# A change to a kernel

A Trainium2 kernel in raw Bass. Each change is traced through the code before it is run; then its result is given, and at the end why.

## The inputs

From the reference program:

~~~python
kernel_name = 'mk_xattn_seq_d4_seqx_r8_43d06f'
~~~

The reference program's inputs, by name, type and shape:

~~~text
x: float32 [32, 64, 256]
ctx_2048: float32 [32, 64, 256]
mask_Bx1xSxS2_ff0: float32 [32, 1, 64, 64]
mask_1x1xSxS2_fc1: float32 [1, 1, 64, 64]
mask_Bx1xSxS2_ff1: float32 [32, 1, 64, 64]
L0_xattn_ln1_scale: float32 [256]
L0_xattn_ln1_offset: float32 [256]
L0_xattn_wq1: float32 [256, 2048]
L0_xattn_bq1: float32 [2048]
L0_xattn_wk1: float32 [256, 2048]
L0_xattn_bk1: float32 [2048]
L0_xattn_wv1: float32 [256, 2048]
L0_xattn_bv1: float32 [2048]
L0_xattn_wo1: float32 [2048, 256]
L0_xattn_bo1: float32 [256]
L0_xattn_bias_k1: float32 [1, 1, 16, 128]
L0_xattn_bias_v1: float32 [1, 1, 16, 128]
L0_xattn_ln2_scale: float32 [256]
L0_xattn_ln2_offset: float32 [256]
L0_xattn_wq2: float32 [256, 2048]
L0_xattn_bq2: float32 [2048]
L0_xattn_wk2: float32 [256, 2048]
L0_xattn_bk2: float32 [2048]
L0_xattn_wv2: float32 [256, 2048]
L0_xattn_bv2: float32 [2048]
L0_xattn_wo2: float32 [2048, 256]
L0_xattn_bo2: float32 [256]
L0_xattn_bias_k2: float32 [1, 1, 16, 128]
L0_xattn_bias_v2: float32 [1, 1, 16, 128]
L0_xattn_ln_mlp_scale: float32 [256]
L0_xattn_ln_mlp_offset: float32 [256]
L0_xattn_w_fc1: float32 [256, 1024]
L0_xattn_b_fc1: float32 [1024]
L0_xattn_w_fc2: float32 [1024, 256]
L0_xattn_b_fc2: float32 [256]
L1_xattn_Wq: float32 [256, 256]
L1_xattn_bq: float32 [256]
L1_xattn_Wk: float32 [256, 64]
L1_xattn_bk: float32 [64]
L1_xattn_Wv: float32 [256, 64]
L1_xattn_bv: float32 [64]
L1_xattn_Wo: float32 [256, 256]
L1_xattn_bo: float32 [256]
L1_xattn_gamma: float32 [256]
L1_xattn_beta: float32 [256]
L2_xattn_Wn: float32 [64, 64]
L2_xattn_bn: float32 [64]
L2_xattn_Wm: float32 [64, 64]
L2_xattn_bm: float32 [64]
L2_xattn_Wl: float32 [64, 64]
L2_xattn_bl: float32 [64]
L2_xattn_Wo: float32 [64, 64]
L2_xattn_bo: float32 [64]
L3_xattn_ln1_s: float32 [256]
L3_xattn_ln1_b: float32 [256]
L3_xattn_w_qkv: float32 [256, 768]
L3_xattn_b_qkv: float32 [768]
L3_xattn_w_ao: float32 [256, 256]
L3_xattn_b_ao: float32 [256]
L3_xattn_ln2_s: float32 [256]
L3_xattn_ln2_b: float32 [256]
L3_xattn_w_q: float32 [256, 256]
L3_xattn_b_q: float32 [256]
L3_xattn_w_kv: float32 [256, 512]
L3_xattn_b_kv: float32 [512]
L3_xattn_w_co: float32 [256, 256]
L3_xattn_b_co: float32 [256]
L3_xattn_ln3_s: float32 [256]
L3_xattn_ln3_b: float32 [256]
L3_xattn_w1: float32 [256, 1024]
L3_xattn_b1: float32 [1024]
L3_xattn_w2: float32 [1024, 256]
L3_xattn_b2: float32 [256]
~~~

## The kernel

This version passes the check below. Parts that the changes do not touch are left out, as marked.

~~~python
from contextlib import ExitStack
import numpy as np
import concourse.bass as bass
from concourse import mybir
F32 = mybir.dt.float32
F32R = mybir.dt.float32r
ALU = mybir.AluOpType
ACT = mybir.ActivationFunctionType
AX = mybir.AxisListType.X
P = 128
BATCH, SEQ, D = 32, 64, 256
TOK = BATCH * SEQ
# ... lines 13 to 18 left out
class Chip:
    def __init__(self, nc, inputs, stack):
        self.nc, self.inputs, self.stack = nc, inputs, stack
# ... lines 22 to 36 left out
    def ps(self, name, shape, stack):
        return stack.enter_context(self.nc.psum_tensor(name, shape, F32))
# ... lines 39 to 66 left out
def keep_warm(chip, pe, bank, count):
    for _ in range(count):
        pe.transpose(bank[:, 0:P], chip.ident[:], chip.ident[:])
def columns(vector):
    return vector.rearrange("(c p) -> p c", p=P)
def load(chip):
    nc, I = chip.nc, chip.inputs
    with ExitStack() as stack:
        rows = chip.sb("ctx_rows", [P, NT, D], F32, stack)
        turned = [chip.ps(f"ctx_turned{g}", [P, CH, GN], stack) for g in range(NG)]
# ... lines 77 to 139 left out
def turn_input(chip, tag, scale=None, offset=None, beside=None):
# ... lines 141 to 143 left out
    with ExitStack() as stack:
# ... lines 145 to 153 left out
        turned = [chip.ps(f"{tag}_turned{b}", [P, CH, GN], stack) for b in range(TB)]
        idle_ps = chip.ps(f"{tag}_idle_ps", [P, P], stack)
# ... lines 156 to 158 left out
        with nc.Block() as block:
# ... lines 160 to 175 left out
            def _(pe):
# ... lines 177 to 188 left out
                for done in range(CH * 2, CH * NG):
                    pe.wait_ge(whole_done if norm else hi_done, done)
                    keep_warm(chip, pe, idle_ps, 10 if norm else 6)
# ... lines 192 to 236 left out
def wide_attention(chip, tag, n):
# ... lines 238 to 249 left out
    with ExitStack() as keep:
# ... lines 251 to 270 left out
        with ExitStack() as stack:
# ... lines 272 to 274 left out
            cols_ps = chip.ps(f"{tag}_cols_ps", [P, 5, H], stack)
# ... lines 276 to 316 left out
        with ExitStack() as stack:
# ... lines 318 to 332 left out
            q_ps, k_ps, v_ps, s_ps, t_ps, c_ps = (
                chip.ps(f"{tag}_{x}_ps", [P, GN], stack) for x in ("q", "k", "v", "s", "t", "c"))
            o_ps = chip.ps(f"{tag}_o_ps", [P, GT, D], stack)
# ... lines 336 to 364 left out
            with nc.Block() as block:
# ... lines 366 to 379 left out
                def _(pool):
# ... lines 381 to 388 left out
                    def slots(i, j, this, mid, prev):
                        n = i * ITEMS + j
                        if j < HP and not prev:
# ... lines 392 to 402 left out
                        if prev and j == 2:
# ... lines 404 to 410 left out
                def _(pe):
                    def slots(i, j, this, mid, prev):
# ... lines 413 to 428 left out
                        if not mid and this:
# ... lines 430 to 432 left out
                        if prev:
# ... lines 434 to 438 left out
                        if prev and not mid:
# ... lines 440 to 444 left out
                        if this:
# ... lines 446 to 448 left out
                        if prev:
# ... lines 450 to 456 left out
                        if this:
                            project(1)
                        if this:
# ... lines 460 to 471 left out
                        if prev and not mid:
# ... lines 473 to 480 left out
                        if prev and p == HP - 1:
# ... lines 482 to 490 left out
                        if this:
# ... lines 492 to 503 left out
                        if prev and p == 0:
# ... lines 505 to 508 left out
                def _(act):
# ... lines 510 to 516 left out
                    def slots(i, j, this, mid, prev):
                        n = i * ITEMS + j
                        p = j % HP
                        if j < HP and not prev:
# ... lines 521 to 523 left out
                        if prev:
# ... lines 525 to 530 left out
                        if this:
                            act.wait_ge(q_made, n + 1)
                            act.activation(q[:], q_ps[:], ACT.Identity, bias=head_bias[p][:, 0:1]).then_inc(q_done, 1)
                        if prev:
# ... lines 535 to 539 left out
                        if this:
# ... lines 541 to 545 left out
                        if prev and j == 2:
                            act.wait_ge(raw_o_in, i * 32 + 32)
                            act.activation(wo[0][:], raw_o[:], ACT.Copy).then_inc(wo_hi_done, 1)
                        if this:
# ... lines 550 to 554 left out
                def _(dve):
# ... lines 556 to 558 left out
                    def slots(i, j, this, mid, prev):
# ... lines 560 to 575 left out
                        if prev:
                            dve.wait_ge(c_hi, n - 1)
                            dve.tensor_tensor(c[p][1][:], c_ps[:], c[p][0][:].bitcast(F32), ALU.subtract).then_inc(c_lo, 1)
                        if mid:
# ... lines 580 to 590 left out
                            if not this:
                                learned.then_inc(learned_done, 1)
                        if mid and not prev:
# ... lines 594 to 598 left out
                        if prev and not mid:
                            dve.wait_ge(learned_turned, 1)
                            dve.tensor_copy(weights_t[:].rearrange("p g q -> p (g q)"), q_ps[:]).then_inc(learned_taken, 1)
                        if prev and not mid:
# ... lines 603 to 611 left out
                        if prev and p == HP - 1:
# ... lines 613 to 623 left out
def dense_mlp(chip, tag, scale, offset, w1, b1, w2, b2, function):
# ... lines 625 to 627 left out
    with ExitStack() as stack:
# ... lines 629 to 638 left out
        with ExitStack() as before:
            b1_ps = chip.ps(f"{tag}_b1_ps", [P, FC], before)
# ... lines 641 to 662 left out
        hidden_ps = [chip.ps(f"{tag}_hidden_ps{b}", [P, GN], stack) for b in range(2)]
        out_ps = chip.ps(f"{tag}_out_ps", [P, GT, 512], stack)
        b2_added, hidden_made, hidden_done, hi_done, lo_done, used, out_free = (
            sem(s) for s in ("b2_added", "hidden_made", "hidden_done", "hi_done", "lo_done", "used", "out_free"))
        with nc.Block() as block:
# ... lines 668 to 673 left out
            def _(pe):
# ... lines 675 to 683 left out
                def group(g, more):
                    for f in range(FC):
# ... lines 686 to 694 left out
                        for t in range(GT):
                            tok = slice(t * P, (t + 1) * P)
                            last = product(pe, out_ps[:, t, 0:D], hidden_hi[f % 2][:, tok], hidden_lo[f % 2][:, tok],
# ... lines 698 to 726 left out
            def _(dve):
# ... lines 728 to 739 left out
                def output(g):
                    dve.wait_ge(used, g * FC + FC)
                    rows = chip.x[:, g * GT:(g + 1) * GT, :] if isinstance(g, int) else chip.x[:, bass.ds(g * GT, GT), :]
                    dve.tensor_tensor(rows, out_ps[:, :, 0:D], rows, ALU.add).then_inc(out_free, 1)
# ... lines 744 to 762 left out
def narrow_attention(chip, tag, heads, kv_heads, norm, q_in, k_in, v_in, out_in, source, mask, multiply, score_scale):
# ... lines 764 to 777 left out
    SC = CT * UT
# ... lines 779 to 794 left out
    with ExitStack() as keep:
# ... lines 796 to 809 left out
        with ExitStack() as stack:
# ... lines 811 to 817 left out
            cols_ps = chip.ps(f"{tag}_cols_ps", [P, NV], stack)
# ... lines 819 to 832 left out
                sp.dma_start(bo_row[:], out_in[1].rearrange("(a n) -> a n", a=1).to_broadcast([P, D])).then_inc(bo_in, 16)
                sp.wait_ge(mask_in, 32 if mask_tiles == 1 else 16)
                sp.wait_ge(bo_in, 16)
            def gpsimd(pool):
                pool.memset(head_pick[:], 1.0)
                pool.memset(side_mask[:], 1.0).then_inc(masks_made, 1)
                pool.wait_ge(masks_made, 1)
                pool.affine_select(out=head_pick[:], in_=head_pick[:], compare_op=ALU.is_ge, fill=0.0, base=0,
                                   pattern=[[-HALF, 2], [-HD, PER]], channel_multiplier=1).then_inc(masks_made, 1)
                pool.wait_ge(masks_made, 2)
                pool.affine_select(out=head_pick[:], in_=head_pick[:], compare_op=ALU.is_ge, fill=0.0, base=HD - 1,
                                   pattern=[[HALF, 2], [HD, PER]], channel_multiplier=-1).then_inc(masks_made, 1)
                side = side_mask[:].rearrange("p (m j) d -> p m j d", j=2)
                pool.affine_select(out=side, in_=side, compare_op=ALU.is_ge, fill=0.0, base=0,
                                   pattern=[[0, kv_heads // 2], [-SEQ, 2], [0, HD]], channel_multiplier=1).then_inc(masks_made, 1)
                pool.wait_ge(masks_made, 4)
                pool.affine_select(out=side, in_=side, compare_op=ALU.is_ge, fill=0.0, base=SEQ - 1,
                                   pattern=[[0, kv_heads // 2], [SEQ, 2], [0, HD]], channel_multiplier=-1).then_inc(masks_made, 1)
                pool.wait_ge(masks_made, 5)
                pool.tensor_tensor(head_mask[:], head_pick[:, 0, :], head_pick[:, 1, :], ALU.add)
                for b in range(2):
                    pool.memset(q[b][:], 0.0)
                    pool.tensor_copy(vb[b][:, :, :, HD], side_mask[:, :, 0].rearrange("p (a h) -> p a h", a=1)
                                     .to_broadcast([P, UT * HB, kv_heads]))
            def tensor(pe):
                pe.wait_ge(bias_spread, 1)
                for i in range(NV):
                    last = pe.matmul(cols_ps[:, i:i + 1], bias_rows[0:1, i, :], chip.one[0:1, 0:1], start=True, stop=True)
                last.then_inc(bias_turned, 1)
            def scalar(act):
                act.wait_ge(raw_in, 64)
                for i, (w_, src) in enumerate(((wv, raw_v), (wo, raw_o), (wq, set_q), (wk, set_k))):
                    if i == 2 and GROUPS > 1:
                        act.wait_ge(ordered_done, 1)
                    act.activation(w_[0][:], src[:], ACT.Copy).then_inc(w_hi_done, 1)
            def vector(dve):
                dve.wait_ge(raw_in, 64)
                dve.wait_ge(bias_in, 48)
                if GROUPS == 1:
                    dve.tensor_copy(bias_rows[:, BQ:BV, :].rearrange("p c f -> p (c f)"), bias_in_rows[:, 0:D + VC])
                else:
                    for c in range(CH):
                        dve.tensor_copy(ordered(set_q[:, c, :]), by_set(raw_q[:, c, :]))
                    dve.tensor_copy(ordered(bias_rows[:, BQ:BK, :].rearrange("p c f -> p (c f)")), by_set(bias_in_rows[:, 0:D]))
                    for side in range(2):
                        half = slice(side * HALF, (side + 1) * HALF)
                        dve.tensor_copy(bias_rows[:, BK, half], bias_in_rows[:, D:D + VC])
                        last = dve.tensor_copy(set_k[:, :, half], raw_k[:])
                    last.then_inc(ordered_done, 1)
                value_bias = bias_in_rows[:, D + VC:D + 2 * VC]
                if GROUPS == 1:
                    last = dve.tensor_copy(bias_rows[:, BV:NV, :].rearrange("p c f -> p (c f)"), value_bias)
                else:
                    last = dve.tensor_copy(bias_rows[:, BV:NV, :].rearrange("p c (k g f) -> p (c k) g f", g=GROUPS, f=HD),
                                           value_bias.rearrange("p (k a f) -> p k a f", a=1, f=HD)
                                           .to_broadcast([1, kv_heads, GROUPS, HD]))
                last.then_inc(bias_spread, 1)
                if multiply:
                    dve.wait_ge(mask_in, 32 if mask_tiles == 1 else 16)
                    dve.tensor_scalar(mask_bias[:], masks[:], -1.0, 10000.0, ALU.add, ALU.mult).then_inc(mask_ready, 1)
                    dve.wait_ge(mask_ready, 1)
                    dve.tensor_scalar(masks[:], masks[:], score_scale, None, ALU.mult)
                if GROUPS > 1:
                    dve.wait_ge(ordered_done, 1)
                for i, (w_, src) in enumerate(((wv, raw_v), (wo, raw_o), (wq, set_q), (wk, set_k))):
                    dve.wait_ge(w_hi_done, i + 1)
                    dve.tensor_tensor(w_[1][:], src[:], w_[0][:].bitcast(F32), ALU.subtract).then_inc(w_lo_done, 1)
                dve.wait_ge(bias_turned, 1)
                dve.tensor_copy(bias_cols[:], cols_ps[:]).then_inc(bias_ready, 1)
            turn_input(chip, f"{tag}h", *norm, beside=dict(sync=sync, gpsimd=gpsimd, tensor=tensor, scalar=scalar, vector=vector))
        stack = keep
        kc = sb("kc", [P, 2, KB * UT, SEQ])
        kb = [sb(f"kb{b}", [P, 2, KB * UT, PER, SEQ]) for b in range(2)]
        score = [sb(f"score{b}", [P, CHUNK, SEQ]) for b in range(2)]
        top = [sb(f"top{b}", [P, CHUNK]) for b in range(2)]
        weight_t = [sb(f"weight_t{b}", [P, CHUNK // 2, P]) for b in range(2)]
        inverse = sb("inverse", [P, heads])
        rows = sb("rows", [P, D])
        o_t = split("o_t", [P, CH, P])
        proj_ps = [chip.ps(f"{tag}_proj_ps{b}", [P, 512], stack) for b in range(2)]
        score_ps = [chip.ps(f"{tag}_score_ps{b}", [P, CHUNK, SEQ], stack) for b in range(2)]
        attn_ps = chip.ps(f"{tag}_attn_ps", [P, 512], stack)
        out_ps = chip.ps(f"{tag}_out_ps", [P, 2, D], stack)
        bo_added = sem("bo_added")
        proj_made, q_taken, k_taken, v_taken, kb_made, scores_made, masked, biased, top_done, shifted, exp_done = (
            sem(s) for s in ("proj_made", "q_taken", "k_taken", "v_taken", "kb_made", "scores_made", "masked", "biased", "top_done", "shifted", "exp_done"))
        turned, turned_taken, attn_made, inverse_done, rows_done, rows_turned, o_hi_done, o_lo_done, out_made, out_added = (
            sem(s) for s in ("turned", "turned_taken", "attn_made", "inverse_done", "rows_done", "rows_turned", "o_hi_done", "o_lo_done", "out_made", "out_added"))
        stage = [split(f"stage{b}", [P, CH, UT * HB * P]) for b in range(2)]
        staged_hi, staged_lo = sem("staged_hi"), sem("staged_lo")
        FILL = ([([Q_STEP], [K_STEP]), ([V_STEP], [V_STEP + 1])] if SC == 2 else
                [([Q_STEP], []), ([K_STEP], []), ([V_STEP], []), ([V_STEP + 1], [])])
        LAG = 1 if SC == 2 else 2
        SPREAD = (SC // 2, SC - 1)
        def units(engine, slot):
            slot(0, 0, True, False, False)
            slot(1, 1, True, True, False)
            with engine.Fori(0, UNITS // 2 - 1) as i:
                for j in (2, 3):
                    slot(i * 2 + j, j, True, True, True)
            slot(UNITS, UNITS, False, True, True)
            slot(UNITS + 1, UNITS + 1, False, False, True)
        def steps(n, mid, prev):
            for s in range(SC):
                def exists(k):
                    return mid if s >= k else prev
                end = s - LAG - 1
                ended = n * UT - UT + end // CT if exists(LAG + 1) and end % CT == CT - 1 else None
                yield s, n * SC - SC + s, exists(1), exists(LAG), ended
        def token_range(n):
            return bass.ds(n * UN, UN) if not isinstance(n, int) else slice(n * UN, (n + 1) * UN)
        with nc.Block() as block:
            @block.gpsimd
            def _(pool):
                pool.tensor_tensor(chip.x[:], chip.x[:], bo_row[:].rearrange("p (a n) -> p a n", a=1)
                                   .to_broadcast([P, NT, D]), ALU.add).then_inc(bo_added, 1)
                def spread_keys(n, u, r):
                    pool.wait_ge(k_taken, n + 1)
                    pool.tensor_tensor(kb[u][:, r, :, :, :],
                                       kc[:, r, :, :].rearrange("p t (a k) -> p t a k", a=1).to_broadcast([P, KB * UT, PER, SEQ]),
                                       head_mask[:].rearrange("p (a h b) -> p a h b", a=1, b=1).to_broadcast([P, KB * UT, PER, SEQ]),
                                       ALU.mult).then_inc(kb_made, 1)
                def slot(n, j, this, mid, prev):
                    u = j % 2
                    for s, m, last, lagged, ended in steps(n, mid, prev):
                        if this and s == SPREAD[0]:
                            spread_keys(n, u, 0)
                        if mid:
                            score_ = score[s % 2]
                            if multiply:
                                mb = mask_bias[:, 0:1, :] if mask_tiles == 1 else mask_bias[:, bass.ds((n - 1) * UT + s // CT, 1), :]
                                pool.wait_ge(masked, m + 1)
                                pool.tensor_tensor(score_[:], score_[:], mb.to_broadcast([P, CHUNK, SEQ]),
                                                   ALU.add).then_inc(biased, 1)
                        if this and s == SPREAD[1]:
                            spread_keys(n, u, 1)
                        if mid:
                            pool.wait_ge(top_done, m + 1)
                            pool.tensor_tensor(score_[:], score_[:], top[s % 2][:].rearrange("p (h a) -> p h a", a=1)
                                               .to_broadcast([P, CHUNK, SEQ]), ALU.subtract).then_inc(shifted, 1)
                units(pool, slot)
            @block.tensor
            def _(pe):
                def project(n, u, s):
                    tokens = token_range(n)
                    out = proj_ps[s % 2]
                    if s == 0 and (not isinstance(n, int) or n > 0):
                        pe.wait_ge(v_taken, n * UT)
                    if s == V_STEP:
                        pe.wait_ge(staged_hi, n + 1)
                        pe.wait_ge(staged_lo, n + 1)
                    if s >= V_STEP:
                        pe.wait_ge(q_taken if s == V_STEP else k_taken, n + 1)
                    if s < V_STEP:
                        src, w_ = (chip_h, wq) if s == Q_STEP else (source, wk)
                        for x in range(QB if s == Q_STEP else KB):
                            feats = slice(x * P, (x + 1) * P)
                            for c in range(CH):
                                last = product(pe, out[:, x * UN:(x + 1) * UN], w_[0][:, c, feats], w_[1][:, c, feats],
                                               src[0][:, c, tokens], src[1][:, c, tokens], start=c == 0, stop=c == CH - 1)
                    else:
                        t = s - V_STEP
                        for b in range(HB):
                            for c in range(CH):
                                both = [stage[u][x][:, c, (t * HB + b) * P:(t * HB + b + 1) * P] for x in range(2)]
                                last = product(pe, out[:, b * VC:(b + 1) * VC], both[0], both[1], wv[0][:, c, :], wv[1][:, c, :],
                                               start=c == 0, stop=c == CH - 1)
                    last.then_inc(proj_made, 1)
                def scores(n, v, s, m):
                    t, part = s // CT, s % CT
                    if s == 0:
                        pe.wait_ge(kb_made, n * 2)
                        pe.wait_ge(q_taken, n)
                    if not isinstance(m, int) or m >= 2:
                        pe.wait_ge(turned_taken, m - 1)
                    flat = score_ps[s % 2][:].rearrange("p h k -> p (h k)")
                    for x in range(2 * CB):
                        block, r = part * CB + x // 2, x % 2
                        last = pe.matmul(flat[:, x * PER * SEQ:(x + 1) * PER * SEQ], q[v][:, block * 2 + r, t, :],
                                         kb[v][:, r, block % KB * UT + t, :, :].rearrange("p h k -> p (h k)"),
                                         start=True, stop=True)
                    last.then_inc(scores_made, 1)
                def turn(m, b):
                    pe.wait_ge(exp_done, m + 1)
                    flat = score[b][:].rearrange("p h k -> p (h k)")
                    out = score_ps[b][:].rearrange("p h k -> p (h k)")
                    for x in range(CHUNK // 2):
                        last = pe.transpose(out[:, x * P:(x + 1) * P], flat[:, x * P:(x + 1) * P], chip.ident[:])
                    last.then_inc(turned, 1)
                def attend(n, m, s, values):
                    tile, t, part = n * UT - UT + s // CT, s // CT % UT, s % CT
                    pe.wait_ge(turned_taken, m + 1)
                    if s == 0:
                        pe.wait_ge(v_taken, n * UT)
                    if part == 0 and (not isinstance(tile, int) or tile > 0):
                        pe.wait_ge(rows_done, tile)
                    for x in range(CHUNK // 2):
                        product_, pair = x // (PER // 2), x % (PER // 2)
                        block, r = part * CB + product_ // 2, product_ % 2
                        for b in range(HB):
                            set_ = block * 2 + (b ^ r)
                            head = set_ * PER + 2 * pair
                            value, col = (head if GROUPS == 1 else 2 * pair), head * HW
                            last = pe.matmul(attn_ps[b * SEQ:(b + 1) * SEQ, col:col + 2 * HW],
                                             weight_t[s % 2][:, x, b * SEQ:(b + 1) * SEQ],
                                             values[:, t * HB + b, value:value + 2, :].rearrange("p h w -> p (h w)"),
                                             start=True, stop=True)
                    last.then_inc(attn_made, 1)
                def turn_rows(tile):
                    pe.wait_ge(rows_done, tile + 1)
                    if not isinstance(tile, int) or tile > 0:
                        pe.wait_ge(out_added, tile)
                    for c in range(CH):
                        last = pe.transpose(out_ps[:, 0, c * P:(c + 1) * P], rows[:, c * P:(c + 1) * P], chip.ident[:])
                    last.then_inc(rows_turned, 1)
                def output(tile):
                    pe.wait_ge(o_hi_done, tile + 1)
                    pe.wait_ge(o_lo_done, tile + 1)
                    for c in range(CH):
                        last = product(pe, out_ps[:, 1, :], o_t[0][:, c, :], o_t[1][:, c, :], wo[0][:, c, :], wo[1][:, c, :],
                                       start=c == 0, stop=c == CH - 1)
                    last.then_inc(out_made, 1)
                def slot(n, j, this, mid, prev):
                    u, v = j % 2, (j - 1) % 2
                    for s, m, last, lagged, ended in steps(n, mid, prev):
                        if mid:
                            scores(n, v, s, m)
                        if ended is not None:
                            turn_rows(ended)
                        if this:
                            for x in FILL[s][0]:
                                project(n, u, x)
                        if last:
                            turn(m - 1, (s - 1) % 2)
                        if lagged and LAG > 1:
                            attend(n, m - LAG, s - LAG, vb[v] if s >= LAG else vb[u])
                        if ended is not None:
                            output(ended)
                        if this:
                            for x in FILL[s][1]:
# ... lines 1073 to 1078 stand in the diff
                def slot(n, j, this, mid, prev):
                    u = j % 2
                    def take(s):
                        if s >= V_STEP:
                            return
                        act.wait_ge(proj_made, n * STEPS + s + 1)
                        if s == K_STEP and mid:
                            act.wait_ge(kb_made, n * 2)
                        for x in range(QB if s == Q_STEP else KB):
                            part = proj_ps[s % 2][:, x * UN:(x + 1) * UN].rearrange("p (t b k) -> p t b k", b=HB, k=SEQ)
                            for r in range(2):
                                for b in range(HB):
                                    half, seq = slice(b * HALF, (b + 1) * HALF), b ^ r
                                    if s == Q_STEP:
                                        out, i = q[u][half, x * 2 + r, :, seq * SEQ:(seq + 1) * SEQ], BQ + x
                                    else:
                                        out, i = kc[half, r, x * UT:(x + 1) * UT, :], BK + x
                                    last = act.activation(out, part[half, :, seq, :], ACT.Identity, bias=bias_cols[half, i:i + 1])
                        last.then_inc(q_taken if s == Q_STEP else k_taken, 1)
                    for s, m, last, lagged, ended in steps(n, mid, prev):
                        if last:
                            act.wait_ge(shifted, m)
                            act.activation(score[(s - 1) % 2][:], score[(s - 1) % 2][:], ACT.Exp).then_inc(exp_done, 1)
                        if ended is not None:
                            act.wait_ge(rows_turned, ended + 1)
                            for c in range(CH):
                                hi = act.activation(o_t[0][:, c, :], out_ps[:, 0, c * P:(c + 1) * P], ACT.Identity,
                                                    bias=bias_cols[:, BV + c:BV + c + 1])
                            hi.then_inc(o_hi_done, 1)
                        if this:
                            for x in FILL[s][0]:
                                take(x)
                        if last:
                            act.wait_ge(turned, m)
                            act.activation(weight_t[(s - 1) % 2][:].rearrange("p x q -> p (x q)"),
                                           score_ps[(s - 1) % 2][:].rearrange("p h k -> p (h k)"), ACT.Copy).then_inc(turned_taken, 1)
                        if this:
                            for x in FILL[s][1]:
                                take(x)
                            if s == 0:
                                for c in range(CH):
                                    hi = act.activation(
                                        stage[u][0][:, c, :].rearrange("p (b r k) -> p b r k", r=2, k=SEQ),
                                        source[0][:, c, token_range(n)].bitcast(F32).rearrange("p (b a k) -> p b a k", a=1, k=SEQ)
                                        .to_broadcast([P, UT * HB, 2, SEQ]), ACT.Copy)
                                hi.then_inc(staged_hi, 1)
                units(act, slot)
            @block.vector
            def _(dve):
                def slot(n, j, this, mid, prev):
                    u = j % 2
                    def mask_scores(s, m):
                        mk = masks[:, 0:1, :] if mask_tiles == 1 else masks[:, bass.ds((n - 1) * UT + s // CT, 1), :]
                        mk = mk.to_broadcast([P, CHUNK, SEQ])
                        dve.wait_ge(scores_made, m + 1)
                        if multiply:
                            dve.tensor_tensor(score[s % 2][:], score_ps[s % 2][:], mk, ALU.mult).then_inc(masked, 1)
                        else:
                            dve.scalar_tensor_tensor(score[s % 2][:], score_ps[s % 2][:], score_scale, mk,
                                                     ALU.mult, ALU.add).then_inc(masked, 1)
                    def take_values(x):
                        if x < V_STEP:
                            return
                        t = x - V_STEP
                        dve.wait_ge(proj_made, n * STEPS + x + 1)
                        dve.tensor_tensor(vb[u][:, t * HB:(t + 1) * HB, :, 0:HD],
                                          proj_ps[x % 2][:, 0:HB * VC].rearrange("p (b h f) -> p b h f", b=HB, f=HD),
                                          side_mask[:].rearrange("p (a h) f -> p a h f", a=1).to_broadcast([P, HB, kv_heads, HD]),
                                          ALU.mult).then_inc(v_taken, 1)
                    def normalise(tile):
                        dve.wait_ge(attn_made, tile * CT + CT)
                        done = attn_ps[:, 0:heads * HW].rearrange("p (h w) -> p h w", w=HW)
                        dve.reciprocal(inverse[:], done[:, :, HD]).then_inc(inverse_done, 1)
                        dve.wait_ge(inverse_done, tile + 1)
                        if GROUPS == 1:
                            dve.tensor_tensor(rows[:].rearrange("p (h f) -> p h f", f=HD), done[:, :, 0:HD],
                                              inverse[:].rearrange("p (h a) -> p h a", a=1).to_broadcast([P, heads, HD]),
                                              ALU.mult).then_inc(rows_done, 1)
                        else:
                            dve.tensor_tensor(rows[:].rearrange("p (k g f) -> p g k f", g=GROUPS, f=HD),
# ... lines 1159 to 1161 left out
                    for s, m, last, lagged, ended in steps(n, mid, prev):
# ... lines 1163 to 1166 left out
                        if ended is not None:
                            dve.wait_ge(o_hi_done, ended + 1)
                            for c in range(CH):
                                lo = dve.scalar_tensor_tensor(o_t[1][:, c, :], out_ps[:, 0, c * P:(c + 1) * P],
# ... lines 1171 to 1173 left out
                        if this and s == 0:
# ... lines 1175 to 1183 left out
                        if this:
                            for x in FILL[s][0]:
                                take_values(x)
                        if ended is not None:
# ... lines 1188 to 1192 left out
                            dve.tensor_tensor(tile, out_ps[:, 1, :], tile, ALU.add).then_inc(out_added, 1)
                        if this:
# ... lines 1195 to 1200 left out
def normalise_rows(chip, tag, gamma, beta, beside):
    nc = chip.nc
    with ExitStack() as stack:
# ... lines 1204 to 1208 left out
        idle_ps = chip.ps(f"{tag}_idle_ps", [P, P], stack)
# ... lines 1210 to 1215 left out
        with nc.Block() as block:
# ... lines 1217 to 1231 left out
            def _(pe):
                pe.wait_ge(done, NG - 1)
                keep_warm(chip, pe, idle_ps, 24)
# ... lines 1235 to 1292 left out
def layer2(chip):
# ... lines 1294 to 1297 left out
    with ExitStack() as stack:
# ... lines 1299 to 1330 left out
        conv_ps = chip.ps(f"{tag}_conv_ps", [P, 2, D], stack)
        value_ps = chip.ps(f"{tag}_value_ps", [P, 512], stack)
        score_ps = chip.ps(f"{tag}_score_ps", [P, HB, CH, D], stack)
        turned_ps = chip.ps(f"{tag}_turned_ps", [P, HB, CH, D], stack)
        mo_ps, out_ps = chip.ps(f"{tag}_mo_ps", [P, 512], stack), chip.ps(f"{tag}_out_ps", [P, 512], stack)
# ... lines 1336 to 1349 left out
        with nc.Block() as block:
            @block.tensor
            def _(pe):
                def slot(n, j, conv, soft, attend, out):
# ... lines 1354 to 1364 left out
                    if out:
# ... lines 1366 to 1368 left out
                        pe.matmul(out_ps[:, 0:D], w_cols[:, 3, :], attended[:], start=True, stop=True).then_inc(out_made, 1)
# ... lines 1370 to 1453 left out
            def _(dve):
# ... lines 1455 to 1459 left out
                def slot(n, j, conv, soft, attend, out):
# ... lines 1461 to 1471 left out
                    if out:
                        dve.wait_ge(out_made, n - 2)
                        tile = tile_of(chip.x, n - 3)
                        dve.scalar_tensor_tensor(tile, out_ps[:, 0:D], bias[:, 3:4], tile, ALU.add, ALU.add).then_inc(out_done, 1)
# ... lines 1476 to 1506 left out
        chip = Chip(nc, inputs, stack)
# ... lines 1508 to 1527 left out
~~~

## The check

Each version is built for the chip and then run in the instruction-level simulator with its race detector on. The run must end, and the outputs must be finite and agree with the reference within bounds. A version can fail by a data race, a semaphore race, a deadlock, NaN or inf, wrong values, a read of memory that it has not written, or a refusal by the build. The simulator fills memory that was never written with NaN and refuses most reads of bytes that still belong to an earlier tile.

## Change 1, to the kernel above

~~~diff
--- before.py
+++ after.py
@@ -1073,6 +1073,8 @@
                                 project(n, u, x)
                         if lagged and LAG == 1:
                             attend(n, m - LAG, s - LAG, vb[v] if s >= LAG else vb[u])
+                        if this and not prev and s <= LAG:
+                            keep_warm(chip, pe, out_ps[:, 0, :], 6)
                 units(pe, slot)
             @block.scalar
             def _(act):
~~~

### Trace

1. The diff has one hunk, in the tensor engine's `slot` of `narrow_attention`, at the end of the body of `for s, m, last, lagged, ended in steps(...)`. Under `this and not prev and s <= LAG` it adds `keep_warm(chip, pe, out_ps[:, 0, :], 6)`: six transposes of `chip.ident` into columns 0 to 127 of `out_ps`. No semaphore, allocation or other engine is altered.

2. Operands. `out_ps` is `[P, 2, D]` in F32, so 2 × 256 × 4 = 2048 bytes per partition, one bank. `out_ps[:, 0, :]` is `[128, 256]`, and `bank[:, 0:P]` inside `keep_warm` takes `[128, 128]`, in bounds. Is it a problem that an access pattern, not a tensor, is passed? `flat[:, x * P:(x + 1) * P]` in `turn` also slices the result of an earlier access, so such slicing is supported. The engine writes PSUM and reads SBUF, which the Trainium skill's PSUM page allows; the fp32 transpose writes the input dtype. The form matches `pe.transpose(out_ps[:, 0, c * P:(c + 1) * P], rows[...], chip.ident[:])`, with `chip.ident` as data, the pair `keep_warm` already uses in the earlier `turn_input` block. So the identity is written before this block.

3. When it is emitted. `units` calls `slot(0, 0, True, False, False)`, `slot(1, 1, True, True, False)`, then the Fori body with `True, True, True`, then two slots with `this` False. The condition therefore holds only in slots 0 and 1. With SC = 2, LAG = 1: s = 0, 1 in both, 24 transposes. With SC = 4, LAG = 2: s = 0, 1, 2 in both, 36 transposes. Nothing is added to the loop or the drain slots.

4. Can a reader of `out_ps` be live then? Readers are ACT after `rows_turned`, DVE after `o_hi_done` on the low parts, and DVE adding `out_ps[:, 1, :]`; each sits under `ended is not None`. `ended` needs `exists(LAG + 1)`, which is `mid` if s >= LAG + 1, else `prev`.
   - SC = 2: s is at most 1, LAG + 1 = 2, so `exists` returns `prev`, False in slots 0 and 1. No tile ends there.
   - SC = 4: in slot 1, only s = 3 has s >= 3, with end = 0. That gives no `ended` either, since CT = 2 there, and the last warm call is at s = 2, earlier in the tensor queue.
   Each warm write is thus ahead of the first `turn_rows`.

5. Is a warm write ordered before the first read? `turn_rows(0)` writes `out_ps[:, 0, :]` and increments `rows_turned` on its last transpose. ACT waits `act.wait_ge(rows_turned, ended + 1)`. The TensorE page states that matmuls start and complete in program order, and a transpose is such a matmul, so warm writes are complete when that increment fires. The DVE copy of the low part waits on `o_hi_done`, which follows that ACT read. No other engine touches this bank before it.

6. Does the warm write damage data or accumulation? At slot 0 and 1 nothing in `out_ps` is wanted: no `output` has run. Afterwards `turn_rows` overwrites both 128-column pieces of half 0 by transposes, and `output` opens half 1 with `start=c == 0`. The PSUM page says a `first_mm` clears the bits of the whole bank × quadrants; the bank holds no open group at that time. Groups of `project` end with `stop` before the warm call, in another tensor, `proj_ps`; the full-bank tensors in the list (`proj_ps` `[P, 512]`, `attn_ps` `[P, 512]`, `out_ps` 2 KiB) do not share banks.

7. Could an earlier tile's bank be hit early? `out_ps` may reuse a bank freed by `cols_ps` or by `turn_input`. Those accesses are in the Block of `turn_input`, which closes before this Block opens. Slot 0's `project(0, 0, 0)` already writes `proj_ps` without a wait on them (`v_taken` is skipped at n = 0), and the warm writes follow it in the queue. The dependence on the Block boundary is therefore not new in kind; the end of the Block itself is not printed.

8. Deadlock: the call adds no wait and no increment, so counts of `proj_made`, `scores_made`, `turned` and the rest are unchanged. It delays later tensor work only. The neighbours before it are `project`, `turn` or `attend`, whose semaphores are attached to their own last instructions; after it comes `scores` or the next `project`, each with whatever waits it already had.

9. Weighing. No fault appears. The riskiest new access is the warm write at s = LAG of slot 1 against ACT's first read of `out_ps[:, 0, :]`; it closes on `exists(LAG + 1)` with `rows_turned` incremented later on the same in-order engine. The residual risk is the left-out Block boundary behaviour. Forecast: it passes.

Verdict before the run: it passes the check (chance of passing: 94 in 100).

### Result

The version passed the check.

## Why change 1 passed

A near version was refused by the build:

~~~text
AssertionError: ran out of PSUM while allocating tensor l1a_idle_ps (dt.float32[128, 128])
  line 1513, in build: layer1(chip)
  line 1278, in layer1: narrow_attention(chip, "l1a", 32, 8, (None, None), (I["Wq"], I["bq"]), (I["Wk"], I["bk"]), (I["Wv"], I["bv"]), (I["Wo"], I["bo"]),
  line 916, in narrow_attention: idle_ps = chip.ps(f"{tag}_idle_ps", [P, P], stack)
  line 38, in ps: return stack.enter_context(self.nc.psum_tensor(name, shape, F32))
~~~

From that version to this one:

~~~diff
--- before.py
+++ after.py
@@ -914,5 +914,4 @@
         attn_ps = chip.ps(f"{tag}_attn_ps", [P, 512], stack)
         out_ps = chip.ps(f"{tag}_out_ps", [P, 2, D], stack)
-        idle_ps = chip.ps(f"{tag}_idle_ps", [P, P], stack)
         bo_added = sem("bo_added")
         proj_made, q_taken, k_taken, v_taken, kb_made, scores_made, masked, biased, top_done, shifted, exp_done = (
@@ -1075,6 +1074,6 @@
                         if lagged and LAG == 1:
                             attend(n, m - LAG, s - LAG, vb[v] if s >= LAG else vb[u])
-                        if this and not prev:
-                            keep_warm(chip, pe, idle_ps, 8)
+                        if this and not prev and s <= LAG:
+                            keep_warm(chip, pe, out_ps[:, 0, :], 6)
                 units(pe, slot)
             @block.scalar
~~~

Warming needs a PSUM target, and this block has no spare one. `idle_ps` is `[P, P]` in F32, 512 bytes, yet the near version stopped at "ran out of PSUM while allocating tensor l1a_idle_ps". The printed list already holds two `proj_ps` (one bank each), two `score_ps` of `[P, CHUNK, SEQ]`, `attn_ps` and `out_ps` (one bank each). The PSUM page gives 8 banks, so the message fits `score_ps` of two banks each; that size is inferred, since `CHUNK` is not printed. Dropping that allocation and passing `out_ps[:, 0, :]` uses memory that already exists.

Borrowing is sound here because it stops before `out_ps` carries data. `this and not prev` keeps the call to slots 0 and 1, and `s <= LAG` keeps it below the first `s` at which `exists(LAG + 1)` can be `mid`. No `turn_rows` or `output` has therefore been issued, and no reader is live. The first reader waits on `rows_turned`, incremented by a later transpose on TensorE; the TensorE page states that matmuls start and complete in program order. A call placed later in the queue could follow `turn_rows(0)` and `output(0)`. Half 0 has been read by then, since `output` waits on `o_hi_done` and `o_lo_done`, but the DVE add of `out_ps[:, 1, :]` could still be reading the same bank (not run).

On a chip. No chip run of this version is shown, and a pass in the simulator leaves that open.

The trace in hindsight. Step 4 decided it: it shows from `exists(LAG + 1)` that no tile ends at `s <= LAG` in slots 0 and 1, and step 5 orders the warm writes before the first ACT read. The counts of 24 and 36 transposes recompute (2 × 2 × 6 and 2 × 3 × 6). Step 7 rested on the unprinted end of the `turn_input` Block; the pass settles that doubt for the simulator only. The trace did not ask whether a bank was free, and did not need to, since the change allocates none; the near run shows how tight that space is.

To carry over. When a warm-up write borrows a live PSUM tile instead of a new one, check that its condition ends before the first real write to that tile, and that the first reader waits on an increment attached to a later matmul or transpose of the same in-order engine.
